# A change to a kernel

A Trainium2 kernel in raw Bass. Each change is traced through the code before it is run; then its result is given, and at the end why.

## The inputs

The reference program's inputs, by name, type and shape:

~~~text
x: float32 [4, 512, 512]
ctx_1024: float32 [4, 512, 256]
L0_attn_weight_qkv: float32 [768, 512]
L0_attn_weight_proj: float32 [512, 512]
L0_xattn_in_proj_w: float32 [512, 256]
L0_xattn_conv_w: float32 [512, 4]
L0_xattn_conv_b: float32 [512]
L0_xattn_x_proj_w: float32 [48, 512]
L0_xattn_dt_proj_w: float32 [512, 16]
L0_xattn_dt_proj_b: float32 [512]
L0_xattn_A_log: float32 [512, 16]
L0_xattn_D: float32 [512]
L0_ffn_lut: float32 [16]
L0_ffn_gate_idx: int32 [1376, 512]
L0_ffn_up_idx: int32 [1376, 512]
L0_ffn_down_idx: int32 [512, 1376]
~~~

## The kernel

This version passes the check below. Parts that the changes do not touch are left out, as marked.

~~~python
import concourse.bass as bass
from concourse import mybir
from contextlib import ExitStack
S, L, H = 4, 512, 512
QT, HD = 4, 32
DM, DI, DS, DR, TAPS = 256, 512, 16, 16, 4
P = 128
LQ = L // S
# ... lines 9 to 16 stand in the diff
EPS = 1e-5
MASKED = -1e30
def decoder_kernel(nc, xT, x, ctxT, wqkvT, wpT, ipT, chan, xpT, dtT, lut, idx, ident_c, headsum_c, spread_c,
                   pick_c, out):
    f32, bf16, i32 = mybir.dt.float32, mybir.dt.bfloat16, mybir.dt.int32
# ... lines 22 to 27 stand in the diff
    top = ExitStack()
    with top:
        def sem(name, ctx=top):
            return ctx.enter_context(nc.semaphore(name))
        ident = top.enter_context(nc.sbuf_tensor("ident", [P, P], f32))
        banks = top.enter_context(nc.psum_tensor("banks", [P, 8, 512], f32))
# ... lines 34 to 36 left out
        rstd = top.enter_context(nc.sbuf_tensor("rstd", [P, 4], f32))
# ... lines 38 to 48 stand in the diff
    ctx = ExitStack()
    with ctx:
        def sb(name, shape, dt=f32):
            return ctx.enter_context(nc.sbuf_tensor(name, shape, dt))
        def sem(name):
            return ctx.enter_context(nc.semaphore(name))
        NH = 4 * QT
        wqkv = sb("wqkv", [P, HT, 6 * P])
        wp = sb("wp", [P, QT, H])
# ... lines 58 to 69 stand in the diff
        score = sb("score", [P, S, S, NH])
        prob = sb("prob", [P, S, S, NH])
# ... lines 72 to 93 stand in the diff
        skip_d = lambda et: ch[:, et, TAPS + 2:TAPS + 3]
        a_log = ch[:, :, TAPS + 3:TAPS + 3 + DS]
# ... lines 96 to 152 stand in the diff
                def load_ctx(m):
# ... lines 154 to 157 left out
                def load_xT(c):
                    if c:
                        sp.wait_ge(q_out, S * c)
                        sp.wait_ge(kv_out, S * c)
                    for t in range(HT):
                        source = xT.rearrange("(t p) (s c l) -> t p s c l", p=P, s=S, c=S)[t, :, :, c, :]
                        sp.dma_start(xT_sb[:, t], source).then_inc(xT_in, 16)
                def load_x(c):
                    if c:
# ... lines 167 to 174 stand in the diff
                        sp.wait_ge(c_stored, 16 * (m + 1))
                    if g >= CR:
                        sp.wait_ge(hc_ready, ET * (g - CR) + ET)
                    sp.dma_start(crep[:, g % CR, :], c_scratch[m, n:n + 1, :].to_broadcast([P, L]))\
                        .then_inc(crep_in[g % CR], 16)
                def store_x1(c):
# ... lines 181 to 190 stand in the diff
                load_ctx(1)
                load_x(0)
# ... lines 193 to 219 stand in the diff
            def _(pe):
# ... lines 221 to 229 stand in the diff
                        pe.wait_ge(kv_ready, S * m + i + 1)
# ... lines 231 to 237 stand in the diff
                        pe.wait_ge(relu_ready, ET * m + i + 1)
                    elif kind == "duT":
                        pe.wait_ge(duT_ready, S * m + i + 1)
                    elif kind == "att":
                        pe.wait_ge(attT_ready, S * m + nth(i) + 1)
# ... lines 243 to 251 left out
                def project_kv(c, s, bank):
# ... lines 253 to 255 left out
                    for t in range(HT):
                        last = mm(banks[:, bank, 0:2 * P], xT_sb[:, t, s, :], wqkv[:, t, QT * P:6 * P],
                                  start=t == 0, stop=t == HT - 1)
                    last.then_inc(kv_out, 1)
                def project_q(c, s, bank):
                    for t in range(HT):
                        last = mm(banks[:, bank, :], xT_sb[:, t, s, :], wqkv[:, t, 0:QT * P],
                                  start=t == 0, stop=t == HT - 1)
                    last.then_inc(q_out, 1)
                def x_proj(m, bank):
# ... lines 266 to 283 stand in the diff
                    for et in range(ET):
# ... lines 285 to 295 stand in the diff
                    for t in range(QT):
                        last = mm(banks[:, bank, :], attT[:, s, t, :], wp[:, t, :], start=t == 0, stop=t == QT - 1)
                    last.then_inc(proj_out, 1)
                def do_job(job):
                    kind, m, i = job
                    wait_for_bank(job)
                    bank = bank_of(job)
# ... lines 303 to 316 left out
                    elif kind == "att":
                        attention_transposed(m, i, bank)
                    else:
                        project(m, i, bank)
                def input_transposed(k):
# ... lines 322 to 340 stand in the diff
                for k in range(UNITS):
# ... lines 342 to 358 stand in the diff
                A(negA[:], a_log, ACT.Exp).then_inc(negA_ready, 1)
                def keep_in(m, et):
# ... lines 361 to 363 left out
                    A(conv_in[:, et, TAPS - 1:], banks[:, bank_of(("in", m, et)), :], ACT.Copy).then_inc(xp_ready, 1)
                def keep_kv(c, s):
                    if s == 0 and c:
                        act.wait_ge(pv_step, N_PV * c)
                    act.wait_ge(kv_out, S * c + s + 1)
# ... lines 369 to 391 stand in the diff
                        .then_inc(bt_ready, 1)
                def absolute(m, et):
                    if et == 0 and m:
                        act.wait_ge(duT_out, S * m)
                    act.wait_ge(delta_out, ET * m + et + 1)
                    A(expneg[:, et, :], banks[:, bank_of(("dt", m, et)), :], ACT.Abs, bias=dt_b(et))\
                        .then_inc(abs_ready, 1)
# ... lines 399 to 404 left out
                def keep_duT(m, lc):
                    if lc == 0 and m:
                        act.wait_ge(scaled_ready, S * DS * m)
                    act.wait_ge(duT_out, S * m + lc + 1)
                    A(duT[:, lc, :], banks[:, bank_of(("duT", m, lc)), :], ACT.Copy).then_inc(duT_ready, 1)
                def exp_scores(c):
# ... lines 411 to 420 stand in the diff
                    if n == 0:
# ... lines 422 to 448 left out
                for et in range(ET):
                    absolute(0, et)
                exp_negative(0)
                keep_q(0, 2)
                keep_q(0, 1)
# ... lines 454 to 534 stand in the diff
                                keep_attT(c, 3)
            @block.vector
            def _(dve):
                V = nc.vector
                def conv(m, i):
                    j, et = CONV[i]
# ... lines 541 to 547 stand in the diff
                    else:
                        dve.wait_ge(conv_tap, 16 * m + conv_count(j - 1, et))
                        V.scalar_tensor_tensor(conv_acc[:, et, :], tap, conv_w(et, j), conv_acc[:, et, :],
                                               ALU.mult, ALU.add).then_inc(conv_tap, 1)
# ... lines 552 to 566 left out
                def softplus(m, et):
                    dve.wait_ge(base_ready, m + 1)
                    dve.wait_ge(ln_ready, m + 1)
                    V.tensor_tensor(delta[:, m % 2, et, :], delta[:, m % 2, et, :], relu[:, et, :], ALU.add)\
# ... lines 571 to 577 stand in the diff
                    dve.wait_ge(prod_ready, S * c + nth(i) + 1)
                    V.tensor_reduce(score[:, i, 0:i + 1, :], buf[:, 0:i + 1, :].rearrange("p j (h d) -> p j h d", d=HD),
                                    AX.X, ALU.add).then_inc(score_ready, 1)
# ... lines 581 to 596 left out
                def residual(c, s):
                    dve.wait_ge(proj_out, S * c + nth(s) + 1)
                    if s == S - 1:
                        dve.wait_ge(x_in, 16 * c + 16)
                    V.tensor_tensor(x_sb[:, s, :], banks[:, bank_of(("proj", c, s)), :], x_sb[:, s, :], ALU.add)\
                        .then_inc(res_ready, 1)
                    dve.wait_ge(res_ready, S * c + nth(s) + 1)
                    V.bn_stats(stats[:, s, :], x_sb[:, s, :]).then_inc(stat_ready, 1)
                    dve.wait_ge(stat_ready, S * c + nth(s) + 1)
                    V.bn_aggr(meanvar[:, s, :], stats[:, s, :]).then_inc(mv_ready, 1)
# ... lines 607 to 609 left out
                def mean_shift(c):
                    dve.wait_ge(rstd_ready, c + 1)
                    V.scalar_tensor_tensor(shift[:], meanvar[:, :, 0], -1.0, rstd[:], ALU.mult, ALU.mult)\
                        .then_inc(shift_ready, 1)
                def normalized(c, s):
                    dve.wait_ge(shift_ready, c + 1)
# ... lines 616 to 631 stand in the diff
                V.tensor_scalar(negA[:], negA[:], -1.0, None, ALU.mult).then_inc(setup_done, 1)
# ... lines 633 to 650 left out
                for b in range(S):
                    more = b + 1 < S
                    m = c = b + 1
                    for n in range(DS):
                        for et in range(ET):
                            at = (n, et)
# ... lines 657 to 665 stand in the diff
                                elif at == (1, 1):
# ... lines 667 to 685 left out
                                elif at == (6, 2):
# ... lines 687 to 694 stand in the diff
                                    positive(m, 3)
                                elif at == (8, 0):
                                    one_plus(m)
                                elif at == (8, 1):
# ... lines 699 to 732 stand in the diff
                def head_products(c, i):
# ... lines 734 to 739 stand in the diff
                    shape = [P, i + 1, QT, P]
                    G.tensor_tensor(buf[:, 0:i + 1, :].rearrange("p j (t d) -> p j t d", d=P),
                                    q[:, i, :].rearrange("p (t d) -> p t d", d=P).unsqueeze(1).to_broadcast(shape),
# ... lines 743 to 778 stand in the diff
                        pool.wait_ge(x1_ready, S * c)
                    G.tensor_tensor(rstd[:], vareps[:], minus_half[:], ALU.pow).then_inc(rstd_ready, 1)
                G.memset(minus_half[:], -0.5).then_inc(half_ready, 1)
# ... lines 782 to 784 left out
                for b in range(S):
                    more = b + 1 < S
                    c = b + 1
# ... lines 788 to 810 stand in the diff
    stats, meanvar, vareps, rstd, shift, minus_half = ln
    ctx = ExitStack()
    with ctx:
        def sb(name, shape, dt=f32):
            return ctx.enter_context(nc.sbuf_tensor(name, shape, dt))
        def sem(name):
            return ctx.enter_context(nc.semaphore(name))
# ... lines 818 to 936 left out
                def residual(b):
                    pe.wait_ge(x1_in[b], 16)
                    for lt in range(4):
                        if b:
                            pe.wait_ge(x2_ready, (b - 1) * 4 + lt + 1)
                        mm(banks[:, 2 + lt, :], ident[:], x1b[b][:, lt, :], start=True, stop=False)
                        if lt == 0:
                            pe.wait_ge(gated, b + 1)
                        for et in range(4):
                            last = mm(banks[:, 2 + lt, et * P:(et + 1) * P], yb[b][:, et, lt * P:(lt + 1) * P],
                                      ident[:], start=False, stop=et == 3)
                        last.then_inc(sum_out, 1)
# ... lines 949 to 1278 left out
    xp = arr("L0_xattn_x_proj_w")
# ... lines 1280 to 1319 left out
~~~

## The check

Each version is built for the chip and then run in the instruction-level simulator with its race detector on. The run must end, and the outputs must be finite and agree with the reference within bounds. A version can fail by a data race, a semaphore race, a deadlock, NaN or inf, wrong values, a read of memory that it has not written, or a refusal by the build. The simulator fills memory that was never written with NaN and refuses most reads of bytes that still belong to an earlier tile. The race detector takes semaphore waits and drains, with what follows from them, as order. Queue order serves between TensorE's matmuls and transposes, except in the row-tile case below; on another engine it does not order a compute instruction's write after an earlier compute instruction's read, whatever the distance. It also counts as data races, when nothing orders them, two engines on one PSUM bank and 32-partition quadrant, reads included; two matmuls from different row tiles of one tiling mode into one bank and quadrant; and two Pool instructions in which different Q7 cores both read or both write the same 16 partitions, the cores being counted from each operand's start partition. A wait on an engine's compute instruction covers its earlier compute instructions. Most reads of SBUF or PSUM bytes last written under another tensor's name are refused, padding included.

## Change 1, to the kernel above

~~~diff
--- before.py
+++ after.py
@@ -9,8 +9,9 @@
 ET = DI // P
 HT = H // P
 CR = 4
-DR_RING = 6
-ST_RING = 6
+DR_RING = 4
+GR = 4
+NB = 4
 F = 1376
 FT = -(-F // P)
 FLAST = F - (FT - 1) * P
@@ -22,6 +23,7 @@
     ALU, ACT, AX = mybir.AluOpType, mybir.ActivationFunctionType, mybir.AxisListType
     x1_scratch = nc.dram_tensor("x1_scratch", [S, L, H], f32, kind="Internal").ap()
     y_scratch = nc.dram_tensor("y_scratch", [S, DI, L], f32, kind="Internal").ap()
+    y2_scratch = nc.dram_tensor("y2_scratch", [S, DI, L], f32, kind="Internal").ap()
     c_scratch = nc.dram_tensor("c_scratch", [S, DS, L], f32, kind="Internal").ap()
     x2_scratch = nc.dram_tensor("x2_scratch", [S, L, H], f32, kind="Internal").ap()
     wd_scratch = nc.dram_tensor("wd_scratch", [FT, P, H], f32, kind="Internal").ap()
@@ -38,11 +40,12 @@
         shift = top.enter_context(nc.sbuf_tensor("shift", [P, 4], f32))
         minus_half = top.enter_context(nc.sbuf_tensor("minus_half", [P, 4], f32))
         stage1(nc, top, ident, banks, (stats, meanvar, vareps, rstd, shift, minus_half), xT, x, ctxT, wqkvT, wpT,
-               ipT, chan, xpT, dtT, ident_c, x1_scratch, y_scratch, c_scratch)
+               ipT, chan, xpT, dtT, ident_c, x1_scratch, y_scratch, y2_scratch,
+               c_scratch)
         stage234(nc, top, ident, banks, (stats, meanvar, vareps, rstd, shift, minus_half), lut, idx,
                  x1_scratch, y_scratch, x2_scratch, wd_scratch, out)
 def stage1(nc, top, ident, banks, ln, xT, x, ctxT, wqkvT, wpT, ipT, chan, xpT, dtT, ident_c, x1_scratch,
-           y_scratch, c_scratch):
+           y_scratch, y2_scratch, c_scratch):
     f32 = mybir.dt.float32
     ALU, ACT, AX = mybir.AluOpType, mybir.ActivationFunctionType, mybir.AxisListType
     stats, meanvar, vareps, rstd, shift, minus_half = ln
@@ -58,12 +61,13 @@
         ip = sb("ip", [P, DM // P, DI])
         ch = sb("ch", [P, ET, TAPS + 3 + DS])
         xp_w = sb("xp_w", [P, ET, 3 * DS])
-        dt_w = sb("dt_w", [DR, DI])
+        dt_w = sb("dt_w", [3 * DS, DI])
         negA = sb("negA", [P, ET, DS])
         ctx_sb = sb("ctx_sb", [P, DM // P, L])
         xT_sb = sb("xT_sb", [P, HT, S, LQ])
         x_sb = sb("x_sb", [P, S, H])
         q = sb("q", [P, S, H])
+        attT = q[:].rearrange("p s (t l) -> p s t l", l=LQ)
         kv = sb("kv", [P, S, 2 * P])
         prod_a = sb("prod_a", [P, 4, H])
         prod_b = sb("prod_b", [P, 3, H])
@@ -72,22 +76,22 @@
         rowmax = sb("rowmax", [P, S, NH])
         rowsum = sb("rowsum", [P, S, NH])
         rowinv = sb("rowinv", [P, S, NH])
-        attT = sb("attT", [P, S, QT, LQ])
         conv_in = sb("conv_in", [P, ET, TAPS - 1 + L])
         conv_acc = sb("conv_acc", [P, ET, L])
         expneg = sb("expneg", [P, ET, L])
-        u = sb("u", [P, 2, ET, L])
+        u = sb("u", [P, ET, L])
         delta = sb("delta", [P, 2, ET, L])
-        bc_rows = sb("bc_rows", [2 * DS, L])
-        dt_lo = sb("dt_lo", [DR, L])
+        bc_dt = sb("bc_dt", [3 * DS, L])
         BT = sb("BT", [P, 2, S, DS])
         duT = sb("duT", [P, S, DI])
         scaled = sb("scaled", [P, 2, S, DI])
         crep = sb("crep", [P, CR, L])
         decay = sb("decay", [P, DR_RING, L])
-        state = sb("state", [P, ST_RING, L])
+        state = sb("state", [P, GR, ET, L])
         relu = conv_in[:, :, TAPS - 1:]
         du = expneg
+        skip = conv_acc
+        b_rows, c_rows, dt_lo = bc_dt[0:DS, :], bc_dt[DS:2 * DS, :], bc_dt[2 * DS:3 * DS, :]
         conv_w = lambda et, j: ch[:, et, j:j + 1]
         conv_b = lambda et: ch[:, et, TAPS:TAPS + 1]
         dt_b = lambda et: ch[:, et, TAPS + 1:TAPS + 2]
@@ -96,57 +100,65 @@
         (ip_in, ch_in, wqkv_in, w_in, ctx_in, xT_in, x_in, negA_ready, setup_done, half_ready, inproj_out, xp_ready,
          conv_tap, u_ready, xproj_out, bc_ready, bt_out, bt_ready, delta_out, abs_ready, expneg_ready, relu_ready,
          onep_ready, ln_ready, corr_ready, base_ready, delta_ready, du_ready, duT_out, duT_ready, scaled_ready,
-         decay_ready, dbu_out, scan_ready, hc_ready, nsum_done, y_ready, kv_out, kv_ready, q_out, q_ready, prod_ready,
+         decay_ready, dbu_out, scan_ready, hc_ready, skip_ready, y_init, odd_first, even_sum, odd_sum, kv_out, kv_ready, q_out, q_ready, prod_ready,
          score_ready, max_ready, sub_ready, exp_ready, sum_ready, inv_ready, prob_ready, pv_step, att_out, attT_ready,
          proj_out, res_ready, stat_ready, mv_ready, ve_ready, rstd_ready, shift_ready, x1_ready, c_stored, x1_out,
          y_out) = [sem(n) for n in (
              "ip_in ch_in wqkv_in w_in ctx_in xT_in x_in negA_ready setup_done half_ready inproj_out xp_ready "
              "conv_tap u_ready xproj_out bc_ready bt_out bt_ready delta_out abs_ready expneg_ready relu_ready "
              "onep_ready ln_ready corr_ready base_ready delta_ready du_ready duT_out duT_ready scaled_ready "
-             "decay_ready dbu_out scan_ready hc_ready nsum_done y_ready kv_out kv_ready q_out q_ready prod_ready "
+             "decay_ready dbu_out scan_ready hc_ready skip_ready y_init odd_first even_sum odd_sum kv_out kv_ready q_out q_ready prod_ready "
              "score_ready max_ready sub_ready exp_ready sum_ready inv_ready prob_ready pv_step att_out attT_ready "
              "proj_out res_ready stat_ready mv_ready ve_ready rstd_ready shift_ready x1_ready c_stored x1_out "
              "y_out").split()]
         crep_in = [sem(f"crep_in{r}") for r in range(CR)]
         UN = DS * ET
         UNITS = S * UN
-        LAG = 4
         N_W = 4
         DOWN = (3, 2, 1, 0)
         nth = lambda s: S - 1 - s
-        PV = ([(3, j) for j in range(4)] + [(3, "half"), (3, "sum")] + [(2, j) for j in range(3)]
-              + [(2, "half"), (2, "sum")] + [(1, 0), (1, 1), (1, "sum"), (0, 0)])
-        PV_DONE = {3: PV.index((3, "sum")) + 1, 2: PV.index((2, "sum")) + 1, 1: PV.index((1, "sum")) + 1,
-                   0: len(PV)}
+        PV = [(i, j) for i in DOWN for j in range(i + 1)]
         N_PV = len(PV)
+        pv_done = lambda i: sum(k + 1 for k in DOWN if k >= i)
         CONV = [(0, 0), (0, 1), (1, 0), (1, 1), (0, 2), (2, 0), (0, 3), (2, 1), (1, 2), (3, 0), (1, 3), (3, 1), (2, 2),
                 (2, 3), (3, 2), (3, 3)]
         conv_count = lambda j, et: CONV.index((j, et)) + 1
         RAMP_JOBS = ([("in", 0, et) for et in range(ET)] + [("kv", 0, s) for s in range(S)] + [("q", 0, 3)]
                      + [("xp", 0, 0), ("bt", 0, 0)] + [("dt", 0, et) for et in range(ET)]
                      + [("q", 0, 2), ("q", 0, 1), ("q", 0, 0)] + [("duT", 0, lc) for lc in range(S)])
-        EARLY_ATT = {(2, 0): 3, (2, 2): 2, (3, 0): 1, (3, 2): 0}
-        JOBS_AT = {(0, 1): ("in", 0), (0, 3): ("in", 1), (1, 1): ("in", 2), (1, 3): ("in", 3),
-                   (2, 1): ("kv", 0), (2, 3): ("kv", 1), (3, 1): ("kv", 2), (3, 3): ("kv", 3),
-                   (4, 1): ("q", 3), (5, 1): ("xp", 0), (5, 3): ("bt", 0),
+        EARLY_ATT = {(1, 0): 3, (1, 2): 2}
+        JOBS_AT = {(0, 2): ("in", 0), (0, 3): ("in", 1), (1, 1): ("in", 2), (1, 3): ("in", 3),
+                   (2, 0): ("att", 1), (2, 1): ("kv", 0), (2, 2): ("att", 0), (2, 3): ("kv", 1),
+                   (3, 1): ("kv", 2), (3, 3): ("kv", 3),
+                   (4, 0): ("proj", 3), (4, 2): ("proj", 2), (5, 0): ("proj", 1), (5, 1): ("xp", 0),
+                   (5, 2): ("proj", 0), (5, 3): ("bt", 0),
                    (6, 0): ("dt", 0), (6, 1): ("dt", 1), (6, 3): ("dt", 2), (7, 0): ("dt", 3),
-                   (7, 2): ("q", 2), (8, 1): ("q", 1), (9, 1): ("q", 0),
-                   (10, 1): ("proj", 3), (11, 1): ("proj", 2), (12, 1): ("proj", 1), (13, 1): ("proj", 0),
-                   (13, 3): ("duT", 0), (14, 0): ("duT", 1), (14, 1): ("duT", 2), (14, 2): ("duT", 3),
-                   (15, 0): ("att", 3), (15, 1): ("att", 2), (15, 2): ("att", 1), (15, 3): ("att", 0)}
+                   (7, 2): ("q", 3), (8, 1): ("q", 2), (9, 1): ("q", 1), (9, 3): ("q", 0),
+                   (12, 2): ("duT", 0), (13, 0): ("duT", 1), (13, 2): ("duT", 2), (14, 0): ("duT", 3),
+                   (15, 2): ("att", 3)}
+        LATE_ATT = {(0, 1): 2}
         def jobs_of(b, n, et):
             out = []
             if b == 0 and (n, et) in EARLY_ATT:
                 out.append(("att", 0, EARLY_ATT[n, et]))
             if (n, et) in JOBS_AT:
                 kind, i = JOBS_AT[n, et]
-                if kind == "proj":
+                if kind == "proj" or kind == "att" and i < 2:
                     out.append((kind, b, i))
                 elif b + 1 < S:
                     out.append((kind, b + 1, i))
+            if b and (n, et) in LATE_ATT:
+                out.append(("att", b, LATE_ATT[n, et]))
             return out
         ORDERED = RAMP_JOBS + [job for b in range(S) for n in range(DS) for et in range(ET) for job in jobs_of(b, n, et)]
-        bank_of = lambda job: 2 + ORDERED.index(job) % 2
+        bank_of = lambda job: NB + ORDERED.index(job) % (8 - NB)
+        def group_sum(g):
+            b, n = divmod(g, DS)
+            if n == 1:
+                return odd_first, 16 * b + 16
+            if n % 2:
+                return odd_sum, 16 * ((DS // 2 - 1) * b + n // 2)
+            return even_sum, 16 * (DS // 2 * b + n // 2 + 1)
         with nc.Block() as block:
             @block.sync
             def _(sp):
@@ -167,8 +179,8 @@
                         sp.wait_ge(x1_out, 16 * c)
                     sp.dma_start(x_sb[:], x.rearrange("s (c p) h -> p s c h", p=P)[:, :, c, :]).then_inc(x_in, 16)
                 def store_c(m):
-                    sp.wait_ge(bc_ready, 2 * m + 1)
-                    sp.dma_start(c_scratch[m], bc_rows[DS:2 * DS, :]).then_inc(c_stored, 16)
+                    sp.wait_ge(bc_ready, m + 1)
+                    sp.dma_start(c_scratch[m], c_rows).then_inc(c_stored, 16)
                 def repeat_c(g):
                     m, n = divmod(g, DS)
                     if n == 0:
@@ -181,10 +193,13 @@
                     sp.wait_ge(x1_ready, S * c + S)
                     sp.dma_start(x1_scratch.rearrange("s (c p) h -> p s c h", p=P)[:, :, c, :], x_sb[:])\
                         .then_inc(x1_out, 16)
-                def store_y(m):
-                    sp.wait_ge(y_ready, ET * m + ET)
-                    sp.dma_start(y_scratch.rearrange("b (t p) l -> p b t l", p=P)[:, m], u[:, m % 2])\
-                        .then_inc(y_out, 16)
+                def store_skip(m):
+                    sp.wait_ge(skip_ready, ET * m + ET)
+                    sp.dma_start(y_scratch.rearrange("b (t p) l -> p b t l", p=P)[:, m], skip[:]).then_inc(y_init, 16)
+                def store_first_odd(m):
+                    sp.wait_ge(hc_ready, UN * m + 2 * ET)
+                    sp.dma_start(y2_scratch.rearrange("b (t p) l -> p b t l", p=P)[:, m],
+                                 state[:, (DS * m + 1) % GR]).then_inc(odd_first, 16)
                 sp.dma_start(ip[:], ipT.rearrange("(t p) n -> p t n", p=P)).then_inc(ip_in, 16)
                 load_ctx(0)
                 load_xT(0)
@@ -193,27 +208,28 @@
                 store_c(0)
                 for g in range(CR - 1):
                     repeat_c(g)
+                store_skip(0)
                 for b in range(S):
                     for n in range(DS):
                         g = DS * b + n + CR - 1
-                        if n == 0:
-                            if b == 0:
-                                load_xT(1)
-                            else:
-                                store_x1(b - 1)
-                        if n == 1 and b:
-                            load_x(b)
-                            store_y(b - 1)
+                        if n == 0 and b == 0:
+                            load_xT(1)
                         if n == 3 and b + 2 < S:
                             load_ctx(b + 2)
                         if n == 6 and b + 1 < S:
                             store_c(b + 1)
                         if n == 11 and b + 2 < S:
                             load_xT(b + 2)
+                        if n == 11 and b + 1 < S:
+                            store_skip(b + 1)
+                        if n == 13:
+                            store_x1(b)
+                        if n == 15 and b + 1 < S:
+                            load_x(b + 1)
                         if g < DS * S:
                             repeat_c(g)
-                store_x1(S - 1)
-                store_y(S - 1)
+                        if n == 2:
+                            store_first_odd(b)
                 sp.wait_ge(x1_out, 16 * S)
                 sp.wait_ge(y_out, 16 * S)
             @block.tensor
@@ -221,9 +237,9 @@
                 mm = nc.tensor.matmul
                 def wait_for_bank(job):
                     at = ORDERED.index(job)
-                    if at < 2:
+                    if at < 8 - NB:
                         return
-                    kind, m, i = ORDERED[at - 2]
+                    kind, m, i = ORDERED[at - 8 + NB]
                     if kind == "in":
                         pe.wait_ge(xp_ready, ET * m + i + 1)
                     elif kind == "kv":
@@ -231,7 +247,7 @@
                     elif kind == "q":
                         pe.wait_ge(q_ready, S * m + nth(i) + 1)
                     elif kind == "xp":
-                        pe.wait_ge(bc_ready, 2 * m + 2)
+                        pe.wait_ge(bc_ready, m + 1)
                     elif kind == "bt":
                         pe.wait_ge(bt_ready, m + 1)
                     elif kind == "dt":
@@ -266,18 +282,18 @@
                     pe.wait_ge(w_in, 16 * N_W)
                     pe.wait_ge(u_ready, ET * m + ET)
                     for et in range(ET):
-                        last = mm(banks[0:3 * DS, bank, :], xp_w[:, et, :], u[:, m % 2, et, :],
+                        last = mm(banks[0:3 * DS, bank, :], xp_w[:, et, :], u[:, et, :],
                                   start=et == 0, stop=et == ET - 1)
                     last.then_inc(xproj_out, 1)
                 def b_transposed(m, bank):
-                    pe.wait_ge(bc_ready, 2 * m + 1)
+                    pe.wait_ge(bc_ready, m + 1)
                     for lc in range(S):
                         last = nc.tensor.transpose(banks[:, bank, lc * DS:(lc + 1) * DS],
-                                                   bc_rows[0:DS, lc * LQ:(lc + 1) * LQ], ident[0:DS, 0:DS])
+                                                   b_rows[:, lc * LQ:(lc + 1) * LQ], ident[0:DS, 0:DS])
                     last.then_inc(bt_out, 1)
                 def delta_mm(m, et, bank):
-                    pe.wait_ge(bc_ready, 2 * m + 2)
-                    mm(banks[:, bank, :], dt_w[:, et * P:(et + 1) * P], dt_lo[:], start=True, stop=True)\
+                    pe.wait_ge(bc_ready, m + 1)
+                    mm(banks[:, bank, :], dt_w[2 * DS:3 * DS, et * P:(et + 1) * P], dt_lo, start=True, stop=True)\
                         .then_inc(delta_out, 1)
                 def du_transposed(m, lc, bank):
                     pe.wait_ge(du_ready, ET * m + ET)
@@ -285,11 +301,13 @@
                         last = nc.tensor.transpose(banks[:, bank, et * P:(et + 1) * P],
                                                    du[:, et, lc * LQ:(lc + 1) * LQ], ident[:])
                     last.then_inc(duT_out, 1)
-                def attention_transposed(c, s, bank):
-                    pe.wait_ge(pv_step, N_PV * c + PV_DONE[s])
+                def attention_transposed(c, i, bank):
+                    buf = prod_a if i in (3, 1) else prod_b
+                    pe.wait_ge(pv_step, N_PV * c + pv_done(i))
                     for t in range(QT):
-                        last = nc.tensor.transpose(banks[:, bank, t * LQ:(t + 1) * LQ], q[:, s, t * P:(t + 1) * P],
-                                                   ident[:])
+                        for j in range(i + 1):
+                            last = mm(banks[:, bank, t * LQ:(t + 1) * LQ], buf[:, j, t * P:(t + 1) * P], ident[:],
+                                      start=j == 0, stop=j == i)
                     last.then_inc(att_out, 1)
                 def project(c, s, bank):
                     pe.wait_ge(attT_ready, S * c + nth(s) + 1)
@@ -322,19 +340,12 @@
                     g, et = divmod(k, ET)
                     if et == 0:
                         pe.wait_ge(scaled_ready, S * g + S)
-                    if k >= 2:
-                        pe.wait_ge(scan_ready, k - 1)
+                    if k >= NB:
+                        pe.wait_ge(scan_ready, k - NB + 1)
                     for lc in range(S):
-                        last = nc.tensor.transpose(banks[:, k % 2, lc * LQ:(lc + 1) * LQ],
+                        last = nc.tensor.transpose(banks[:, k % NB, lc * LQ:(lc + 1) * LQ],
                                                    scaled[:, g % 2, lc, et * P:(et + 1) * P], ident[:])
                     last.then_inc(dbu_out, 1)
-                def add_to_sum(k):
-                    b, n, et = k // UN, k // ET % DS, k % ET
-                    if n == 0 and b:
-                        pe.wait_ge(y_ready, ET * (b - 1) + et + 1)
-                    pe.wait_ge(hc_ready, k + 1)
-                    mm(banks[:, 4 + et, :], ident[:], state[:, k % ST_RING, :], start=n == 0, stop=n == DS - 1)\
-                        .then_inc(nsum_done, 1)
                 pe.wait_ge(ip_in, 16)
                 for job in RAMP_JOBS:
                     do_job(job)
@@ -342,17 +353,13 @@
                     input_transposed(k)
                     for job in jobs_of(k // UN, k // ET % DS, k % ET):
                         do_job(job)
-                    if k >= LAG:
-                        add_to_sum(k - LAG)
-                for k in range(UNITS - LAG, UNITS):
-                    add_to_sum(k)
             @block.scalar
             def _(act):
                 A = nc.scalar.activation
                 act.dma_start(ch[:], chan).then_inc(ch_in, 16)
                 act.dma_start(wqkv[:], wqkvT.rearrange("(t p) n -> p t n", p=P)).then_inc(wqkv_in, 16)
                 act.dma_start(xp_w[:], xpT.rearrange("(t p) n -> p t n", p=P)).then_inc(w_in, 16)
-                act.dma_start(dt_w[:], dtT).then_inc(w_in, 16)
+                act.dma_start(dt_w[2 * DS:3 * DS, :], dtT).then_inc(w_in, 16)
                 act.dma_start(ident[:], ident_c).then_inc(w_in, 16)
                 act.dma_start(wp[:], wpT.rearrange("(t p) n -> p t n", p=P)).then_inc(w_in, 16)
                 act.wait_ge(ch_in, 16)
@@ -369,23 +376,27 @@
                     A(kv[:, s, :], banks[:, bank_of(("kv", c, s)), 0:2 * P], ACT.Copy).then_inc(kv_ready, 1)
                 def keep_q(c, s):
                     if s == S - 1 and c:
-                        act.wait_ge(att_out, S * c)
+                        act.wait_ge(proj_out, S * c)
                     act.wait_ge(q_out, S * c + nth(s) + 1)
                     A(q[:, s, :], banks[:, bank_of(("q", c, s)), :], ACT.Copy).then_inc(q_ready, 1)
                 def silu_u(m):
-                    if m >= 2:
-                        act.wait_ge(y_out, 16 * (m - 1))
+                    if m:
+                        act.wait_ge(du_ready, ET * m)
+                        act.wait_ge(skip_ready, ET * m)
                     for et in range(ET):
                         act.wait_ge(conv_tap, 16 * m + conv_count(TAPS - 1, et))
-                        A(u[:, m % 2, et, :], conv_acc[:, et, :], ACT.Silu).then_inc(u_ready, 1)
+                        A(u[:, et, :], conv_acc[:, et, :], ACT.Silu).then_inc(u_ready, 1)
                 def keep_bc(m):
-                    bank = bank_of(("xp", m, 0))
                     if m:
                         act.wait_ge(c_stored, 16 * m)
                         act.wait_ge(bt_out, m)
+                        act.wait_ge(delta_out, ET * m)
                     act.wait_ge(xproj_out, m + 1)
-                    A(bc_rows[:], banks[0:2 * DS, bank, :], ACT.Copy).then_inc(bc_ready, 1)
-                    A(dt_lo[:], banks[2 * DS:3 * DS, bank, :], ACT.Copy).then_inc(bc_ready, 1)
+                    A(bc_dt[:], banks[0:3 * DS, bank_of(("xp", m, 0)), :], ACT.Copy).then_inc(bc_ready, 1)
+                def skip_term(m):
+                    act.wait_ge(ln_ready, m + 1)
+                    for et in range(ET):
+                        A(skip[:, et, :], u[:, et, :], ACT.Copy, scale=skip_d(et)).then_inc(skip_ready, 1)
                 def keep_bt(m):
                     act.wait_ge(bt_out, m + 1)
                     A(BT[:, m % 2].rearrange("p c n -> p (c n)"), banks[:, bank_of(("bt", m, 0)), 0:S * DS], ACT.Copy)\
@@ -411,10 +422,8 @@
                     act.wait_ge(sub_ready, c + 1)
                     A(prob[:], prob[:], ACT.Exp, scale=float(HD) ** -0.5).then_inc(exp_ready, 1)
                 def keep_attT(c, s):
-                    if s == S - 1 and c:
-                        act.wait_ge(proj_out, S * c)
                     act.wait_ge(att_out, S * c + nth(s) + 1)
-                    A(attT[:, s].rearrange("p t l -> p (t l)"), banks[:, bank_of(("att", c, s)), :], ACT.Copy)\
+                    A(attT[:, s], banks[:, bank_of(("att", c, s)), :].rearrange("p (t l) -> p t l", l=LQ), ACT.Copy)\
                         .then_inc(attT_ready, 1)
                 def scale_input(g):
                     m, n = divmod(g, DS)
@@ -454,81 +463,76 @@
                 log_onep(0)
                 keep_q(0, 0)
                 act.wait_ge(setup_done, 3)
-                for et in range(S):
-                    keep_duT(0, et)
+                for lc in range(S):
+                    keep_duT(0, lc)
                 scale_input(0)
                 decays(0)
                 exp_scores(0)
+                skip_term(0)
                 for b in range(S):
                     more = b + 1 < S
                     m = c = b + 1
                     for n in range(DS):
+                        g = DS * b + n + 1
                         if more:
                             if n == 1:
                                 keep_in(m, 1)
                             elif n == 2:
                                 keep_in(m, 3)
-                            elif n == 3:
-                                if b == 0:
-                                    keep_attT(0, 2)
-                                keep_kv(c, 1)
-                            elif n == 4:
-                                if b == 0:
-                                    keep_attT(0, 0)
-                                keep_kv(c, 3)
-                                silu_u(m)
                             elif n == 6:
                                 keep_bt(m)
+                                absolute(m, 0)
                             elif n == 7:
                                 absolute(m, 2)
                                 absolute(m, 3)
                                 exp_negative(m)
                             elif n == 8:
                                 log_onep(m)
-                        if b and n == 0:
-                            for s in DOWN[1:]:
-                                keep_attT(b, s)
-                        g = DS * b + n + 1
+                            elif n == 9:
+                                skip_term(m)
+                            elif n == 10:
+                                keep_q(c, 0)
+                        if n == 2 and b == 0:
+                            keep_attT(0, 3)
+                            keep_attT(0, 2)
+                        if n == 3:
+                            keep_attT(b, 1)
+                            if more:
+                                keep_kv(c, 1)
+                        if n == 4 and more:
+                            keep_kv(c, 3)
+                            silu_u(m)
                         if g < DS * S and n < DS - 1:
                             scale_input(g)
-                        if more:
-                            if n == 6:
-                                absolute(m, 0)
-                            elif n == 14:
-                                keep_duT(m, 0)
-                                keep_duT(m, 1)
-                        if g < DS * S and n < DS - 1:
                             decays(g)
+                        if n == 0 and b:
+                            keep_attT(b, 2)
+                        if n == 2 and more:
+                            keep_kv(c, 0)
+                        if n == 3:
+                            keep_attT(b, 0)
+                            if more:
+                                keep_kv(c, 2)
                         if more:
                             if n == 0:
                                 keep_in(m, 0)
                             elif n == 1:
                                 keep_in(m, 2)
-                            elif n == 2:
-                                if b == 0:
-                                    keep_attT(0, 3)
-                                keep_kv(c, 0)
-                            elif n == 3:
-                                if b == 0:
-                                    keep_attT(0, 1)
-                                keep_kv(c, 2)
-                            elif n == 4:
-                                keep_q(c, 3)
                             elif n == 5:
                                 keep_bc(m)
                             elif n == 6:
                                 absolute(m, 1)
                             elif n == 7:
+                                keep_q(c, 3)
+                            elif n == 8:
                                 keep_q(c, 2)
-                            elif n == 8:
+                            elif n == 9:
                                 keep_q(c, 1)
-                            elif n == 9:
-                                keep_q(c, 0)
-                            elif n == 11:
+                            elif n == 12:
                                 exp_scores(c)
                             elif n == 14:
-                                keep_duT(m, 2)
-                                keep_duT(m, 3)
+                                for lc in range(S):
+                                    keep_duT(m, lc)
                             elif n == 15:
                                 scale_input(g)
                                 decays(g)
@@ -541,7 +545,7 @@
                     tap = conv_in[:, et, j:j + L]
                     if j == 0:
                         if et == 0 and m:
-                            dve.wait_ge(ln_ready, m)
+                            dve.wait_ge(y_init, 16 * m)
                         dve.wait_ge(xp_ready, ET * m + et + 1)
                         V.tensor_scalar(conv_acc[:, et, :], tap, conv_w(et, 0), conv_b(et), ALU.mult, ALU.add)\
                             .then_inc(conv_tap, 1)
@@ -571,7 +575,7 @@
                         .then_inc(delta_ready, 1)
                 def delta_u(m, et):
                     dve.wait_ge(delta_ready, ET * m + et + 1)
-                    V.tensor_tensor(du[:, et, :], delta[:, m % 2, et, :], u[:, m % 2, et, :], ALU.mult)\
+                    V.tensor_tensor(du[:, et, :], delta[:, m % 2, et, :], u[:, et, :], ALU.mult)\
                         .then_inc(du_ready, 1)
                 def head_sums(c, i):
                     buf = prod_a if i in (3, 1) else prod_b
@@ -616,16 +620,14 @@
                     V.tensor_scalar(x_sb[:, s, :], x_sb[:, s, :], rstd[:, s:s + 1], shift[:, s:s + 1],
                                     ALU.mult, ALU.add).then_inc(x1_ready, 1)
                 def scan(k):
+                    g, et = divmod(k, ET)
+                    if et == 0 and g >= GR:
+                        summed, count = group_sum(g - GR)
+                        dve.wait_ge(summed, count)
                     dve.wait_ge(dbu_out, k + 1)
                     dve.wait_ge(decay_ready, k + 1)
-                    if k >= ST_RING:
-                        dve.wait_ge(nsum_done, k - ST_RING + 1)
-                    V.tensor_tensor_scan(state[:, k % ST_RING, :], decay[:, k % DR_RING, :], banks[:, k % 2, :], 0.0,
+                    V.tensor_tensor_scan(state[:, g % GR, et, :], decay[:, k % DR_RING, :], banks[:, k % NB, :], 0.0,
                                          ALU.mult, ALU.add).then_inc(scan_ready, 1)
-                def skip_add(b, et):
-                    dve.wait_ge(nsum_done, UN * b + UN - ET + et + 1)
-                    V.scalar_tensor_tensor(u[:, b % 2, et, :], u[:, b % 2, et, :], skip_d(et), banks[:, 4 + et, :],
-                                           ALU.mult, ALU.add).then_inc(y_ready, 1)
                 V.memset(conv_in[:, :, 0:TAPS - 1], 0.0).then_inc(setup_done, 1)
                 V.memset(score[:], MASKED).then_inc(setup_done, 1)
                 dve.wait_ge(negA_ready, 1)
@@ -657,9 +659,6 @@
                             scan(UN * b + ET * n + et)
                             if b == 0 and at == (0, 0):
                                 softmax_quotient(0)
-                            if b:
-                                if at in ((0, 2), (0, 3), (1, 0), (1, 1)):
-                                    skip_add(b - 1, (et + 2) % 4)
                             if more:
                                 if at == (1, 0):
                                     conv(m, 0)
@@ -687,8 +686,6 @@
                                     positive(m, 0)
                                 elif at == (6, 3):
                                     positive(m, 1)
-                                elif at == (7, 0):
-                                    head_sums(c, 3)
                                 elif at == (7, 1):
                                     positive(m, 2)
                                 elif at == (7, 2):
@@ -699,34 +696,28 @@
                                     correction(m)
                                 elif at == (8, 2):
                                     softplus_base(m)
-                                elif at == (8, 3):
-                                    head_sums(c, 2)
                                 elif n == 9:
                                     softplus(m, et)
                                 elif n == 10:
                                     delta_u(m, et)
-                                    if et == 2:
-                                        head_sums(c, 1)
-                                elif at == (11, 0):
+                                    if et in (0, 3):
+                                        head_sums(c, 3 if et == 0 else 2)
+                                elif at == (11, 1):
+                                    head_sums(c, 1)
+                                elif at == (11, 2):
                                     head_sums(c, 0)
-                                elif at == (11, 1):
+                                elif at == (11, 3):
                                     softmax_difference(c)
-                                elif at == (12, 0):
+                                elif at == (13, 0):
                                     softmax_quotient(c)
-                            if at in ((10, 2), (11, 2), (12, 2), (13, 2)):
-                                residual(b, 13 - n)
-                            elif at == (15, 0):
+                            if at in ((4, 2), (5, 0), (5, 2), (6, 0)):
+                                residual(b, {(4, 2): 3, (5, 0): 2, (5, 2): 1, (6, 0): 0}[at])
+                            elif at == (7, 0):
                                 variance(b)
-                            elif at == (15, 1):
+                            elif at == (8, 3):
                                 mean_shift(b)
-                            elif at == (15, 2):
-                                normalized(b, 0)
-                                normalized(b, 1)
-                            elif at == (15, 3):
-                                normalized(b, 2)
-                                normalized(b, 3)
-                for et in range(ET):
-                    skip_add(S - 1, et)
+                            elif n == 12:
+                                normalized(b, et)
             @block.gpsimd
             def _(pool):
                 G = nc.gpsimd
@@ -734,6 +725,8 @@
                     buf = prod_a if i in (3, 1) else prod_b
                     if i == S - 1:
                         pool.wait_ge(kv_ready, S * c + S)
+                        if c:
+                            pool.wait_ge(att_out, S * c)
                     if i < 2:
                         pool.wait_ge(score_ready, S * c + nth(i + 2) + 1)
                     pool.wait_ge(q_ready, S * c + nth(i) + 1)
@@ -743,36 +736,45 @@
                                     kv[:, 0:i + 1, 0:P].unsqueeze(2).to_broadcast(shape), ALU.mult)\
                         .then_inc(prod_ready, 1)
                 def weighted_values(c, at):
-                    i, what = PV[at]
+                    i, j = PV[at]
                     buf = prod_a if i in (3, 1) else prod_b
                     if at == 0:
                         pool.wait_ge(prob_ready, c + 1)
-                    if what in ("half", "sum"):
-                        pool.wait_ge(pv_step, N_PV * c + at)
-                    if i == 3 and what == "half":
-                        G.tensor_tensor(buf[:, 0:2, :], buf[:, 0:2, :], buf[:, 2:4, :], ALU.add).then_inc(pv_step, 1)
-                    elif what == "half":
-                        G.tensor_tensor(buf[:, 0, :], buf[:, 0, :], buf[:, 2, :], ALU.add).then_inc(pv_step, 1)
-                    elif what == "sum":
-                        G.tensor_tensor(q[:, i, :], buf[:, 0, :], buf[:, 1, :], ALU.add).then_inc(pv_step, 1)
-                    else:
-                        j = what
-                        if (i, j) == (1, 0):
-                            pool.wait_ge(pv_step, N_PV * c + PV_DONE[3])
-                        shape = [P, QT, 4, HD]
-                        dst = q[:, 0, :] if i == 0 else buf[:, j, :]
-                        G.tensor_tensor(dst.rearrange("p (t g d) -> p t g d", t=QT, d=HD),
-                                        prob[:, i, j, :].rearrange("p (t g) -> p t g", g=4).unsqueeze(3)
-                                        .to_broadcast(shape),
-                                        kv[:, j, P:2 * P].rearrange("p (g d) -> p g d", d=HD).unsqueeze(1)
-                                        .to_broadcast(shape), ALU.mult).then_inc(pv_step, 1)
+                    if i < 2 and j == 0:
+                        pool.wait_ge(att_out, S * c + nth(i + 2) + 1)
+                    shape = [P, QT, 4, HD]
+                    G.tensor_tensor(buf[:, j, :].rearrange("p (t g d) -> p t g d", t=QT, d=HD),
+                                    prob[:, i, j, :].rearrange("p (t g) -> p t g", g=4).unsqueeze(3)
+                                    .to_broadcast(shape),
+                                    kv[:, j, P:2 * P].rearrange("p (g d) -> p g d", d=HD).unsqueeze(1)
+                                    .to_broadcast(shape), ALU.mult).then_inc(pv_step, 1)
                 def output_product(k):
                     g, et = divmod(k, ET)
                     if et == 0:
                         pool.wait_ge(crep_in[g % CR], 16 * (g // CR) + 16)
                     pool.wait_ge(scan_ready, k + 1)
-                    G.tensor_tensor(state[:, k % ST_RING, :], state[:, k % ST_RING, :], crep[:, g % CR, :], ALU.mult)\
+                    G.tensor_tensor(state[:, g % GR, et, :], state[:, g % GR, et, :], crep[:, g % CR, :], ALU.mult)\
                         .then_inc(hc_ready, 1)
+                def add_group(g):
+                    b, n = divmod(g, DS)
+                    if n == 1:
+                        return
+                    summed, count = group_sum(g)
+                    pool.wait_ge(hc_ready, ET * g + ET)
+                    if n == 0:
+                        pool.wait_ge(y_init, 16 * b + 16)
+                    elif n == 3:
+                        pool.wait_ge(odd_first, 16 * b + 16)
+                    else:
+                        pool.wait_ge(summed, count - 16)
+                    total = y2_scratch if n % 2 else y_scratch
+                    pool.dma_start(total.rearrange("b (t p) l -> p b t l", p=P)[:, b], state[:, g % GR],
+                                   accum_op=ALU.add).then_inc(summed, 16)
+                def add_odd_sum(b):
+                    pool.wait_ge(even_sum, 8 * DS * (b + 1))
+                    pool.wait_ge(odd_sum, 16 * (DS // 2 - 1) * (b + 1))
+                    pool.dma_start(y_scratch[b].rearrange("(t p) l -> p t l", p=P),
+                                   y2_scratch[b].rearrange("(t p) l -> p t l", p=P), accum_op=ALU.add).then_inc(y_out, 16)
                 def inverse_root(c):
                     pool.wait_ge(ve_ready, c + 1)
                     if c:
@@ -788,23 +790,32 @@
                     for n in range(DS):
                         for et in range(ET):
                             at = (n, et)
-                            output_product(UN * b + ET * n + et)
-                            if b == 0 and 1 <= ET * n + et:
-                                for at_pv in range(2 * (ET * n + et) - 2, min(2 * (ET * n + et), N_PV)):
-                                    weighted_values(0, at_pv)
+                            k = UN * b + ET * n + et
+                            output_product(k)
+                            if et == 1 and k >= ET:
+                                add_group(k // ET - 1)
+                            if b == 0 and k and 2 * k - 2 < N_PV:
+                                weighted_values(0, 2 * k - 2)
+                                weighted_values(0, 2 * k - 1)
+                            if b and at in ((0, 1), (0, 2), (0, 3)):
+                                weighted_values(b, 6 + et)
+                            if b and at == (4, 0):
+                                add_odd_sum(b - 1)
                             if more:
-                                if at == (5, 1):
+                                if at == (8, 1):
                                     head_products(c, 3)
-                                elif at == (8, 0):
+                                elif at == (9, 1):
                                     head_products(c, 2)
-                                elif at == (9, 1):
+                                elif at == (10, 1):
                                     head_products(c, 1)
-                                elif at == (10, 1):
+                                elif at == (10, 3):
                                     head_products(c, 0)
-                                elif 0 <= 4 * (n - 12) + et - 1 < N_PV:
-                                    weighted_values(c, 4 * (n - 12) + et - 1)
-                            if at == (15, 0):
+                                elif 0 <= ET * (n - 13) + et - 2 < 7:
+                                    weighted_values(c, ET * (n - 13) + et - 2)
+                            if at == (7, 2):
                                 inverse_root(b)
+                add_group(DS * S - 1)
+                add_odd_sum(S - 1)
 def stage234(nc, top, ident, banks, ln, lut, idx, x1_scratch, y_scratch, x2_scratch, wd_scratch, out):
     f32, f32r, i32 = mybir.dt.float32, mybir.dt.float32r, mybir.dt.int32
     ALU, ACT, AX = mybir.AluOpType, mybir.ActivationFunctionType, mybir.AxisListType
~~~

### Trace

1. Hunks in order.
- Constants: DR_RING 4, new GR 4 and NB 4; ST_RING goes.
- y2_scratch is added and passed to stage1.
- SBUF: dt_w gets 48 rows, attT becomes a view of q, u has one slot, bc_dt replaces bc_rows and dt_lo, state becomes [P, 4, ET, L], and skip is conv_acc.
- Semaphores: skip_ready, y_init, odd_first, even_sum, odd_sum replace nsum_done and y_ready.
- PV has 10 entries; the job tables are new; banks are 0-3 for inputs and 4-7 for jobs; group_sum is new.
- SP: store_skip and store_first_odd replace store_y; store_x1 and load_x move.
- PE: waits go four jobs back, delta_mm moves to partitions 32-47, attention sums by matmul, add_to_sum goes.
- ACT: single keep_bc, new skip_term, new order of keeps.
- DVE: scan waits on group sums, skip_add goes, several calls move.
- Pool: weighted_values writes products only; add_group and add_odd_sum are accumulating DMAs.

2. Space. Bytes per partition: attT -8192, u -8192, row tensors -2048, decay -4096, state 32768 - 12288 = +20480. The net is -2048, so the layout shrinks.

3. Are the operands at partition 32 legal? `dt_w[2 * DS:3 * DS, ...]` and `dt_lo` both start at 32 with K = 16. The Trainium skill's TensorE page allows row starts 0/32/64/96. The DMA fills exactly rows 32-47 and keep_bc fills 0-47. Row tile 0 (bt) and row tile 32 (dt 3) share bank 7: indices 39 and 43, or 10 and 14 in the ramp. dt 3 waits `bt_ready` of the job four back, and ACT had waited on bt_out, so they are ordered.

4. Job order for b = 0. Indices: in 0/1 = 22, 23, att 3 = 24, in 2 = 25, att 2 = 26, in 3 = 27, att 1 = 28, kv 0 = 29, att 0 = 30, kv 1 = 31, kv 2 = 32, kv 3 = 33, proj 3 = 34. att 1 at (2,0) needs job 24 kept, which ACT does before scale_input at n = 2. kv 2 needs 28, kept early in n = 3. proj 3 at (4,0) needs 30, kept late in n = 3, after group 4's inputs were made. bt at (5,3) needs bc_ready; keep_bc follows decays of group 6, which need scan 23, and input_transposed(23) precedes bt. No cycle there. For b = 1, att 2 = 53, in 3 = 57 needs 53 (kept at n = 0), and kv 2 = 62 needs 58 (kept at n = 3). These also advance.

5. Products. pv_done gives 4, 7, 9, 10. Pool at k = 4 runs entry 7, (1,0), which waits att_out 1; PE issues att 3 at unit 4 after its input transpose. Entry 9 at k = 5 waits att_out 2; PE reaches att 2 at unit 6 without needing Pool's k = 5. weighted_values' products in prod_a and prod_b are overwritten only after `att_out`. In PE's sum each t region finishes before the next start flag, so clearing the bank's bits harms nothing.

6. attT over q: keep_attT follows att_out, which follows prob_ready and so every score product. keep_q waits `proj_out, S * c`, after PE's last read of attT.

7. Can skip_term overwrite conv_acc while DVE still uses it for the logarithm correction? Bodies of one_plus and correction are left out. For m >= 1, ACT at n = 8 runs decays(9); with DR_RING 4 that reuse needs the scans of group 8, if the unprinted wait keeps its ring form, and scan (8,3) follows correction and base. In the ramp, keep_duT depends on du_ready and hence on softplus. conv then waits `y_init, 16 * m`, and silu_u waits du_ready and skip_ready. No printed fault.

8. group_sum by numbers. b = 0: even groups 0, 2, ..., 14 have counts 16, 32, ..., 128; odd groups 3, 5, ..., 15 have 16, ..., 112. b = 1: group 16 has even count 144, group 18 has 160, group 19 has odd count 128. Each add waits `count - 16`, except n = 0, which waits only y_init, and n = 3, which waits only odd_first.

9. Does n = 3 allow two odd_sum DMAs in flight at the boundary? Group 15 is issued at (0,1) of b = 1 and group 19 at (4,1). add_group(19) waits hc_ready 80, which needs scans of group 19, and `scan` at g = 19 waits group_sum(15) = odd_sum 112. Group 15 has completed before 19 starts, so the reuse distance closes this.

10. Is n = 0 closed likewise? Group 14 is issued at (15,1) of b = 0 with `.then_inc(even_sum, 16)`, taking 112 to 128. Group 16 is issued at (1,1) of b = 1, taking it to 144. Waits before that issue include:
- hc_ready 68, i.e. group 16's products, whose scans waited group_sum(12) = 112;
- y_init 32;
- output_product up to k = 69, whose scan belongs to group 17 and waited group_sum(13), an odd_sum count;
- add_group(15), which waits odd_sum 96.

None needs even_sum 128. The first wait for it is DVE's before scan 72 (group 18), and nothing makes Pool pass through that before issuing group 16. PE, ACT and SP never wait on even_sum.

11. So DMAs 14 and 16 can both be in flight on even_sum, and DVE's `dve.wait_ge(summed, count)` with 128 can be met by a mixture of their increments. The Trainium skill's DMA page describes exactly this: engines finish independently, and two in-flight DMAs sharing one semaphore let a wait pass before the first has landed. Being on the same Pool queue does not order their completions. Consequently scan 72 could overwrite state slot 18 % 4 = 2 while DMA 14 still reads 14 % 4 = 2. The pattern recurs at groups 30/32 and 46/48.

12. Remaining places. store_first_odd reads slot 1; scan of group 5 waits odd_first 16. add_odd_sum(0) at (4,0) follows Pool's wait for 144 in add_group(18). DRAM accumulates go out from the Pool queue, the software path where accumulation is allowed. x_sb: load_x(b+1) follows store_x1(b) and DVE's residual waits x_in.

13. Weighing: banks, job order and aliases show no printed fault. The unclosed spot is even_sum across the batch boundary, where group 14's and group 16's increments are unordered and DVE waits for 128. The data overlap on state slot 2 derives from that ambiguous wait, so the forecast is a semaphore race reported first.

Verdict before the run: it fails with a semaphore race (chance of passing: 10 in 100).

### Result

The version failed with a semaphore race.

~~~text
SemaphoreRace: DVE (I-3925) waits for semaphore $138 even_sum >= 128, which can be met by Pool (I-5026) (incremented it to 128) and also by Pool (I-5055) (incremented it to 144): on hardware the wait may pass after either.
~~~

## Trying a fix

Steps 10 and 11 found it: DVE's `even_sum >= 128` guards group 18's reuse of slot 2; the Pool increments to 128 and 144 are groups 14 and 16. `add_group` at n = 0 must first wait for the preceding batch's last even count.

~~~diff
--- before.py
+++ after.py
@@ -764,4 +764,6 @@
                     if n == 0:
                         pool.wait_ge(y_init, 16 * b + 16)
+                        if b:
+                            pool.wait_ge(summed, count - 16)
                     elif n == 3:
                         pool.wait_ge(odd_first, 16 * b + 16)
~~~

For groups 16, 32 and 48, `count - 16` is 128, 256 and 384, the total after groups 14, 30 and 46. The later increment is then ordered after those that DVE counts. Those DMAs were issued earlier by Pool, so no deadlock arises, and no space is added. Odd sums are already closed by group 19's scans. The remaining risk is a fault hidden in the new aliases or job order. Chance of passing: 85 in 100.

The patched version passed the check.

The pass confirms that ordering the batch boundary removes the race, and that nothing hidden behind it fails the check; the patched version was not run on a chip. The patch cures the fault. It gives up one overlap: at (1, 1) of a new batch Pool now waits for the preceding batch's last even-group DMA before it goes on. No other printed place needs mending.

## Why change 1 failed

The deciding rule is in the Trainium skill's DMA page: a DMA's engines finish independently, so two DMAs in flight on one semaphore can fill a count before the first has landed. Before the change no DMA was involved: TensorE summed the states, and `scan` waited on its `nsum_done`.

A chip could meet this fault: group 18's scans could overwrite state that DMA 14 is still reading. This is not run on a chip.

The trace in hindsight. The forecast was right. Steps 8, 10 and 11 decided it.

One detail in step 3 is false: "share bank 7: indices 39 and 43, or 10 and 14 in the ramp". Jobs 39 and 43 are in bank 4 + 3 = 7, but 10 % 4 = 14 % 4 = 2 puts the ramp pair in bank 6. The ordering argument is unaffected.

Step 7 rested on left-out bodies, and steps 4 and 7 on the unprinted wait of the decay ring. The patched version, which leaves those lines alone, settles that doubt for the check only, as it does for the job order and the aliases.

To carry over. When a chain of DMAs counts on one semaphore and each issue waits for the previous count, check the branch where the chain restarts (here n = 0 of a new batch). If nothing puts its increment after the earlier increments, or after the wait that counts them, that wait can pass before the earlier DMA has landed. The branch at n = 3 also waits on another semaphore, but the scans of step 9 order it.
